# A change to a kernel

A Trainium2 kernel in raw Bass. Each change is traced through the code before it is run; then its result is given, and at the end why.

## The inputs

From the reference program:

~~~python
kernel_name = 'mk_gnn_resnorm_d4_gnn_r64_f7ae83'
~~~

The reference program's inputs, by name, type and shape:

~~~text
x: float32 [100000, 128]
src: int32 [50000]
dst: int32 [50000]
edge_attr_3: float32 [50000, 3]
edge_weight: float32 [50000]
L0_gnn_W: float32 [128, 128]
L0_gnn_att: float32 [1, 4, 64]
L0_gnn_bias: float32 [128]
L1_gnn_Wq: float32 [128, 128]
L1_gnn_Wk: float32 [128, 128]
L1_gnn_Wv: float32 [128, 128]
L1_gnn_Wo: float32 [128, 128]
L2_gnn_W0: float32 [128, 128]
L2_gnn_b0: float32 [128]
L2_gnn_W1: float32 [128, 128]
L2_gnn_b1: float32 [128]
L3_gnn_W_up0: float32 [32, 32]
L3_gnn_W_up1: float32 [32, 32]
L3_gnn_mlp_w0: float32 [8, 64]
L3_gnn_mlp_b0: float32 [64]
L3_gnn_mlp_w1: float32 [64, 64]
L3_gnn_mlp_b1: float32 [64]
L3_gnn_mlp_w2: float32 [64, 128]
L3_gnn_mlp_b2: float32 [128]
L3_gnn_W_out0: float32 [64, 32]
L3_gnn_W_out1: float32 [64, 32]
~~~

## The kernel

This version passes the check below. Parts that the changes do not touch are left out, as marked.

~~~python
from contextlib import ExitStack
import concourse.bass as bass
from concourse import mybir
ALU = mybir.AluOpType
ACT = mybir.ActivationFunctionType
F32 = mybir.dt.float32
I32 = mybir.dt.int32
P = 128
N = 100000
E = 50000
D = 128
HEADS = 4
# ... lines 13 to 17 left out
G = 8
SUPER = P * G
NSUPER = -(-N // SUPER)
LAST = N - SUPER
BUFS = 4
ITEMS = NSUPER
EIGHTS = CHUNKS // 8
PER_BUF = [-(-(ITEMS - u) // BUFS) for u in range(BUFS)]
# ... lines 26 to 33 left out
assert CHUNKS == 4 * ITEMS and EP >= E and N < PAD_ID
# ... lines 35 to 72 left out
def pipeline(engine, *parts, first=0, last=None):
    latest = max(lag for _, lag in parts)
    last = ITEMS + latest if last is None else last
    start = max(1 + -(-latest // BUFS) + 1, -(-first // BUFS))
    end = min(last, ITEMS) // BUFS
    def slot(t, u):
        for f, lag in parts:
            v = u - lag
            if not isinstance(t, int) or 0 <= BUFS * t + v < ITEMS:
                f(t + v // BUFS, v % BUFS)
    for q in range(first, start * BUFS):
        slot(q // BUFS, q % BUFS)
    with engine.Fori(start, end) as t:
        for u in range(BUFS):
            slot(t, u)
    for q in range(end * BUFS, last):
        slot(q // BUFS, q % BUFS)
def is_item(t, u, item):
    return isinstance(t, int) and BUFS * t + u == item
def node_rows(table, t, u):
    base = LAST if is_item(t, u, ITEMS - 1) else t * (BUFS * SUPER) + u * SUPER
# ... lines 94 to 96 left out
def four(tile, t, u):
    return tile[:, bass.ds(4 * BUFS * t + 4 * u, 4)]
# ... lines 99 to 102 left out
def prepare(nc, A, T, K):
    with ExitStack() as ctx:
# ... lines 105 to 185 left out
        def _(act):
# ... lines 187 to 192 left out
            for tile, name in [(K["bias0"], "L0_gnn_bias"), (K["b0"], "L2_gnn_b0"), (K["b1"], "L2_gnn_b1"), (K["mb2"], "L3_gnn_mlp_b2")]:
                act.dma_start(tile[:], A[name].rearrange("(a d) -> a d", a=1).broadcast_to([P, D])).then_inc(w_loaded, 16)
# ... lines 195 to 313 left out
def sort_and_scores(nc, A, T, K):
    with ExitStack() as ctx:
# ... lines 316 to 320 left out
        tp = ps("tp", [P, G, P])
# ... lines 322 to 342 left out
        turned = sem("turned")
# ... lines 344 to 349 left out
        def _(pool):
            pool.iota(place[:], pattern=[[1, SORTF]], base=0, channel_multiplier=SORTF).then_inc(place_ready, 1)
            def gather(t, u):
                wait_item(pool, gathered, t, u, 4, 64)
                wait_item(pool, xd_stored, t, u, 4, 16)
                pool.tensor_copy(ring[u][:], four(K["dst_idx"], t, u)).then_inc(ring_ready[u], 1)
# ... lines 356 to 362 left out
        def _(dve):
# ... lines 364 to 392 left out
            def turn_blocks(now):
                turns.append(now)
                dve.sem_inc(records_ready, 1)
                dve.wait_ge(turned, len(turns))
# ... lines 397 to 417 left out
        def _(pe):
            def turn(t, u):
                pe.wait_ge(x_loaded[u], 16 * t + 16)
                wait_item(pe, x_copied, t, u, 1)
                for g in range(G):
                    tr = pe.transpose(tp[:, g, :], x[u][:, g, :], K["ident"][:])
                tr.then_inc(x_turned[u], 1)
            def score(t, u):
                pe.wait_ge(x_copied[u], t + 1)
                wait_item(pe, s_ready, t, u, 2)
                for g in range(G):
                    mm = pe.matmul(sps[u % 2][:, g, 0:8], xT[u % 2][:, g, :], K["wa"][:], start=True, stop=True)
                mm.then_inc(scored[u], 1)
            before, more, place_now = 44, 8, 0
            for n, now in enumerate(turns):
# ... lines 433 to 440 left out
                tr.then_inc(turned, 1)
            pipeline(pe, (turn, 0), (score, 1), first=place_now)
        @block.scalar
        def _(act):
            def copy(t, u):
                act.wait_ge(x_turned[u], t + 1)
                wait_item(act, scored, t, u, 2)
                act.copy(xT[u % 2][:], tp[:]).then_inc(x_copied[u], 1)
            def take(t, u):
                act.wait_ge(scored[u], t + 1)
                wait_item(act, s_stored, t, u, 4, 16)
                act.copy(s[u][:], sps[u % 2][:, :, 0:8]).then_inc(s_ready[u], 1)
            pipeline(act, (copy, 0), (take, 2))
        @block.sync
        def _(sp):
# ... lines 456 to 463 left out
            def store_s(t, u):
                sp.wait_ge(s_ready[u], t + 1)
                if is_item(t, u, ITEMS - 1):
                    wait_item(sp, s_stored, t, u, 1, 16)
                sp.dma_start(node_rows(T["scores"], t, u), s[u][:]).then_inc(s_stored[u], 16)
            def zero_agg(t, u):
                if is_item(t, u, ITEMS - 1):
# ... lines 471 to 509 left out
def find_segments(dve, link, turner, seg, ids):
# ... lines 511 to 520 left out
    for col, row in [(ids[:, 0:1], seg["r_first"]), (ids[:, F - 1:F], seg["r_end"]), (seg["fullcol"][:], seg["r_full"])]:
        turn_by_vector(dve, turner, lambda scr: dve.tensor_copy(scr[:, 0:H], col.broadcast_to([P, H])))
# ... lines 523 to 574 left out
def gat_softmax(nc, A, T, K):
    with ExitStack() as ctx:
# ... lines 577 to 598 left out
        x_loaded, x_used, o_zeroed, o_stored = sems("x_loaded"), sems("x_used"), sem("o_zeroed"), sems("o_stored")
        norm = norm_of(sb, sems, K["eps"], y * 2, [tile[:, :, 0:D] for tile in o] * 2, width=G, bufs=2)
# ... lines 601 to 609 left out
        def _(sp):
# ... lines 611 to 618 left out
            def store_o(t, u):
                sp.wait_ge(norm["normed"][u], t + 1)
                if is_item(t, u, ITEMS - 1):
                    wait_item(sp, o_stored, t, u, 1, 16)
                sp.dma_start(node_rows(T["x1"], t, u), o[u % 2][:]).then_inc(o_stored[u], 16)
            pipeline(sp, (load_x, 0), (store_w, 2), (store_o, 3))
            for u in range(BUFS):
                sp.wait_ge(w_stored[u], 16 * PER_BUF[u])
                sp.wait_ge(o_stored[u], 16 * PER_BUF[u])
        @block.vector
        def _(dve):
# ... lines 630 to 635 left out
            def fill_ring(t, u):
                wait_item(dve, gathered, t, u, 4, 128)
                dve.tensor_copy(ring[u][:, 0, :], four(src_idx, t, u))
                dve.tensor_copy(ring[u][:, 1, :], four(dst_idx, t, u)).then_inc(ring_ready[u], 1)
# ... lines 640 to 643 left out
            def add_bias(t, u):
                dve.wait_ge(wp_ready[u], t + 1)
                wait_item(dve, w_stored, t, u, 4, 16)
                dve.tensor_tensor(w[u][:], wp[:], K["mb2"][:].unsqueeze(1).broadcast_to([P, 4, D]), ALU.add).then_inc(w_ready[u], 1)
            def shift_x(t, u):
                dve.wait_ge(x_loaded[u], 16 * t + 16)
                wait_item(dve, norm["normed"], t, u, 2)
# ... lines 651 to 655 left out
            pipeline(dve, (fill_ring, 0), (shift_x, 1), (lambda t, u: norm_scale(norm, dve, t, u), 2), (add_bias, 2), (take_rows, 4))
# ... lines 657 to 677 left out
            def give_rows(t, u):
                wait_item(dve, scattered, t, u, 4, 64)
                dve.tensor_copy(row_o[u][:], four_each(al, t, u).rearrange("p h j -> p j h"))
                dve.tensor_copy(out_ring[u][:], four(edge_idx, t, u)).then_inc(out_ready[u], 1)
            pipeline(dve, (give_rows, 0))
        @block.scalar
        def _(act):
# ... lines 685 to 688 left out
            def second(t, u):
# ... lines 690 to 693 left out
            pipeline(act, (first, 0), (second, 1), (lambda t, u: norm_root(norm, act, t, u), 1),
                     (lambda t, u: norm_apply(norm, act, t, u, o_stored), 2))
            act.wait_ge(shifted, 1)
            nc.scalar.activation(al[:], al[:], ACT.Exp).then_inc(ex_ready, 1)
            nc.scalar.activation(mx[:], mx[:], ACT.Exp, scale=-1.0).then_inc(ex_ready, 1)
        @block.tensor
        def _(pe):
            def first(t, u):
                wait_item(pe, h1_done, t, u, 1)
                for j in range(4):
                    mm = pe.matmul(hp1[:, j, :], K["m0g"][:, (4 * u + j) % 8, :], radial_block(K, t, u), start=True, stop=True)
                mm.then_inc(h1_ready[u], 1)
            def second(t, u):
# ... lines 707 to 710 left out
            def third(t, u):
                pe.wait_ge(h2_done[u], t + 1)
                wait_item(pe, w_ready, t, u, 1)
                for j in range(4):
                    mm = pe.matmul(wp[:, j, :], h2[u % 2][:, j, :], K["m2"][:], start=True, stop=True)
                mm.then_inc(wp_ready[u], 1)
            pipeline(pe, (first, 0), (second, 1), (third, 2))
            turn_by_tensor(pe, turner, K["ident"])
        @block.gpsimd
        def _(pool):
# ... lines 721 to 729 left out
            def scatter(t, u):
# ... lines 731 to 736 left out
            pipeline(pool, (scatter, 0))
# ... lines 738 to 740 left out
def gat_sums(nc, A, T, K):
    with ExitStack() as ctx:
# ... lines 743 to 749 left out
        turned = [ps(f"turned{i}", [P, 4, P]) for i in range(2)]
# ... lines 751 to 772 left out
        def _(dve):
# ... lines 774 to 784 left out
            for h in each:
                dve.wait_ge(rows_turned, h + 1)
                dve.tensor_copy(K["totB"][:, h, :].rearrange("p (r b) -> p b r", b=4), turned[h % 2][:, :, 0:quarter]).then_inc(rows_taken, 1)
            dve.wait_ge(roots_ready, 1)
            dve.reciprocal(K["dinvB"][:], K["dsqrtB"][:])
        @block.scalar
        def _(act):
            act.wait_ge(rows_taken, HEADS + 1)
            act.activation(K["dsqrtB"][:], K["totB"][:, HEADS, :], ACT.Sqrt, bias=K["one"][:, 0:1]).then_inc(roots_ready, 1)
        @block.tensor
        def _(pe):
            turn_by_tensor(pe, turner, K["ident"])
            pe.wait_ge(rows_loaded, 16 * (HEADS + 1))
            for h in each:
                if h >= 2:
                    pe.wait_ge(rows_taken, h - 1)
                for b in range(4):
                    tr = pe.transpose(turned[h % 2][:, b, :], rows[:, h, b * P:(b + 1) * P], K["ident"][:])
                tr.then_inc(rows_turned, 1)
    end_stage(nc, owned)
def over_rows(vector):
    return vector[:].unsqueeze(1).broadcast_to([P, G, D])
def over_columns(scalars):
    return scalars.unsqueeze(2).broadcast_to([P, G, D])
def norm_of(sb, sems, eps, y, o, width=G, root_degree=None, bufs=BUFS):
    norm = {"y": y, "o": o, "eps": eps, "root_degree": root_degree, "width": width, "bufs": bufs}
    for name, shape in [("stats", [P, width, 6]), ("diff", [P, width]), ("mv", [P, width, 2]), ("sd", [P, width]),
                        ("rs", [P, width]), ("nb", [P, width])]:
        norm[name] = [sb(f"{name}{u}", shape) for u in range(BUFS)]
    for name in ("stats_ready", "root_ready", "scale_ready", "normed", "chain", "weighted"):
        norm[name] = sems(f"norm_{name}")
# ... lines 816 to 830 left out
def norm_root(norm, act, t, u):
    act.wait_ge(norm["stats_ready"][u], t + 1)
    act.activation(norm["sd"][u][:], norm["mv"][u][:, :, 1], ACT.Sqrt, bias=norm["eps"][:, 0:1], scale=1.0 / D).then_inc(norm["root_ready"][u], 1)
def norm_scale(norm, dve, t, u):
    dve.wait_ge(norm["root_ready"][u], t + 1)
    wait_item(dve, norm["normed"], t, u, 4)
    if norm["root_degree"] is not None:
        dve.tensor_tensor(norm["sd"][u][:], norm["sd"][u][:], norm["root_degree"](t, u), ALU.mult).then_inc(norm["weighted"][u], 1)
        dve.wait_ge(norm["weighted"][u], t + 1)
    dve.reciprocal(norm["rs"][u][:], norm["sd"][u][:]).then_inc(norm["chain"][u], 1)
    dve.wait_ge(norm["chain"][u], 4 * t + 4)
    dve.scalar_tensor_tensor(out=norm["nb"][u][:], in0=norm["mv"][u][:, :, 0], scalar=-0.5, in1=norm["rs"][u][:],
                             op0=ALU.mult, op1=ALU.mult).then_inc(norm["scale_ready"][u], 1)
def norm_apply(norm, act, t, u, stored, by=16):
    act.wait_ge(norm["scale_ready"][u], t + 1)
    wait_item(act, stored, t, u, norm["bufs"], by)
    for g in range(norm["width"]):
        ac = act.activation(norm["o"][u][:, g, :], norm["y"][u][:, g, :], ACT.Identity,
                            bias=norm["nb"][u][:, g:g + 1], scale=norm["rs"][u][:, g:g + 1])
    ac.then_inc(norm["normed"][u], 1)
def move_nodes(sp, load, table, tiles, ready, stored):
    def store(t, u):
        sp.wait_ge(ready[u], t + 1)
        if is_item(t, u, ITEMS - 1):
            wait_item(sp, stored, t, u, 1, 16)
        sp.dma_start(node_rows(table, t, u), tiles[u][:]).then_inc(stored[u], 16)
    pipeline(sp, (load, 0), (store, 5))
    for u in range(BUFS):
        sp.wait_ge(stored[u], 16 * PER_BUF[u])
def first_layer(nc, A, T, K):
    with ExitStack() as ctx:
# ... lines 862 to 867 left out
        tp = [ps(f"tp{v}", [P, 4, P]) for v in range(2)]
        hp = [ps(f"hp{v}", [P, 4, D]) for v in range(2)]
        loaded, turned, copied, multiplied = sems("loaded"), sems("turned"), sems("copied"), sems("multiplied")
        scaled, used, stored, scattered = sems("scaled"), sems("used"), sems("stored"), sems("scattered")
        ring_ready, o_zeroed = sems("ring_ready"), sem("o_zeroed")
        norm = norm_of(sb, sems, K["eps"], y, [tile[:, :, 0:D] for tile in o], width=4)
        block = ctx.enter_context(nc.Block())
        @block.sync
        def _(sp):
            def load(t, u):
                wait_item(sp, used, t, u, 4)
                wait_item(sp, turned, t, u, 4)
                sp.dma_start(x[u][:], edge_rows(T["xdst"], t, u)).then_inc(loaded[u], 16)
            def store(t, u):
                sp.wait_ge(norm["normed"][u], t + 1)
                sp.dma_start(edge_rows(T["x1dst"], t, u), o[u][:, :, 0:D]).then_inc(stored[u], 16)
            pipeline(sp, (load, 0), (store, 5))
# ... lines 885 to 887 left out
        def _(pe):
            def turn(t, u):
                pe.wait_ge(loaded[u], 16 * t + 16)
                wait_item(pe, copied, t, u, 2)
                for j in range(4):
                    tr = pe.transpose(tp[u % 2][:, j, :], x[u][:, j, :], K["ident"][:])
                tr.then_inc(turned[u], 1)
            def multiply(t, u):
                pe.wait_ge(copied[u], t + 1)
                wait_item(pe, used, t, u, 2)
                for j in range(4):
                    mm = pe.matmul(hp[u % 2][:, j, :], xT[u % 2][:, j, :], K["wh"][:], start=True, stop=True)
                mm.then_inc(multiplied[u], 1)
            pipeline(pe, (turn, 0), (multiply, 1))
        @block.scalar
        def _(act):
            def copy(t, u):
                act.wait_ge(turned[u], t + 1)
                wait_item(act, multiplied, t, u, 2)
                act.copy(xT[u % 2][:], tp[u % 2][:]).then_inc(copied[u], 1)
            def apply(t, u):
                wait_item(act, scattered, t, u, 4, 64)
                norm_apply(norm, act, t, u, stored)
            act.wait_ge(o_zeroed, BUFS)
            pipeline(act, (copy, 0), (lambda t, u: norm_root(norm, act, t, u), 2), (apply, 3))
        @block.vector
        def _(dve):
            def multiply(t, u):
                dve.wait_ge(multiplied[u], t + 1)
                wait_item(dve, norm["normed"], t, u, 4)
                dve.tensor_tensor(y[u][:].rearrange("p j (a c) -> p j a c", a=HEADS),
                                  hp[u % 2][:].rearrange("p j (a c) -> p j a c", a=HEADS),
                                  four_each(K["totB"], t, u)[:, 0:HEADS].rearrange("p a j -> p j a").unsqueeze(3).broadcast_to([P, 4, HEADS, HC]),
                                  ALU.mult)
                dve.tensor_tensor(x[u][:], x[u][:], K["bias0"][:].unsqueeze(1).broadcast_to([P, 4, D]), ALU.add).then_inc(scaled[u], 1)
            def add(t, u):
# ... lines 924 to 927 left out
                dve.tensor_copy(ring[u][:], four(K["scat_idx"], t, u)).then_inc(ring_ready[u], 1)
# ... lines 929 to 933 left out
            pipeline(dve, (multiply, 0), (lambda t, u: norm_scale(norm, dve, t, u), 1), (add, 0))
        @block.gpsimd
        def _(pool):
            def scatter(t, u):
                pool.wait_ge(ring_ready[u], t + 1)
                pool.wait_ge(norm["normed"][u], t + 1)
# ... lines 940 to 943 left out
            pipeline(pool, (scatter, 0))
# ... lines 945 to 947 left out
def final_layer(nc, A, T, K, out):
    with ExitStack() as ctx:
# ... lines 950 to 955 left out
        norm = norm_of(sb, sems, K["eps"], y, o)
        block = ctx.enter_context(nc.Block())
        @block.sync
        def _(sp):
            def load(t, u):
# ... lines 961 to 963 left out
            move_nodes(sp, load, out, o, norm["normed"], stored)
        @block.vector
        def _(dve):
            def add(t, u):
                dve.wait_ge(loaded[u], 32 * t + 32)
                wait_item(dve, norm["normed"], t, u, 4)
# ... lines 970 to 972 left out
            pipeline(dve, (add, 0), (lambda t, u: norm_scale(norm, dve, t, u), 1))
        @block.scalar
        def _(act):
            pipeline(act, (lambda t, u: norm_root(norm, act, t, u), 0), (lambda t, u: norm_apply(norm, act, t, u, stored), 1))
    end_stage(nc, owned)
def gcn_nodes(nc, T, K, name, z_table, weight, bias, out_table, x_table=None):
    normed = x_table is not None
    with ExitStack() as ctx:
# ... lines 981 to 985 left out
        x = [sb(f"x{u}", [P, G, D]) for u in range(BUFS)] if normed else None
        xs = [sb(f"xs{u}", [P, 4, D]) for u in range(BUFS)]
        ring = [sb(f"ring{u}", [P, 4], I32) for u in range(BUFS)]
        tp = [ps(f"tp{v}", [P, G, P]) for v in range(2)]
        hp = [ps(f"hp{v}", [P, G, D]) for v in range(2)]
        loaded, turned, copied = sems("loaded"), sems("turned"), sems("copied")
        multiplied, taken, ready, stored = sems("multiplied"), sems("taken"), sems("ready"), sems("stored")
        x_loaded, x_scaled, x_used = sems("x_loaded"), sems("x_scaled"), sems("x_used")
        ring_ready, gathered, xs_stored = sems("ring_ready"), sems("gathered"), sems("xs_stored")
        norm = norm_of(sb, sems, K["eps"], y, o) if normed else None
        done = norm["normed"] if normed else ready
        block = ctx.enter_context(nc.Block())
        @block.sync
        def _(sp):
            def load(t, u):
                wait_item(sp, turned, t, u, 4)
                sp.dma_start(z[u][:], node_rows(z_table, t, u)).then_inc(loaded[u], 16)
                if normed:
                    wait_item(sp, x_used, t, u, 4)
                    sp.dma_start(x[u][:], node_rows(x_table, t, u)).then_inc(x_loaded[u], 16)
            def store_xs(t, u):
                sp.wait_ge(gathered[u], 64 * t + 64)
                sp.dma_start(edge_rows(T["xsrc"], t, u), xs[u][:]).then_inc(xs_stored[u], 16)
            def store(t, u):
                sp.wait_ge(done[u], t + 1)
# ... lines 1011 to 1017 stand in the diff
        @block.tensor
        def _(pe):
            def turn(t, u):
                pe.wait_ge(loaded[u], 16 * t + 16)
                wait_item(pe, copied, t, u, 2)
                for g in range(G):
                    tr = pe.transpose(tp[u % 2][:, g, :], z[u][:, g, :], K["ident"][:])
                tr.then_inc(turned[u], 1)
            def multiply(t, u):
                pe.wait_ge(copied[u], t + 1)
                wait_item(pe, taken, t, u, 2)
                for g in range(G):
                    mm = pe.matmul(hp[u % 2][:, g, :], uT[u % 2][:, g, :], weight[:], start=True, stop=True)
                mm.then_inc(multiplied[u], 1)
            pipeline(pe, (turn, 0), (multiply, 1))
        @block.scalar
        def _(act):
            def copy(t, u):
                act.wait_ge(turned[u], t + 1)
                wait_item(act, multiplied, t, u, 2)
                act.copy(uT[u % 2][:], tp[u % 2][:]).then_inc(copied[u], 1)
            def activate(t, u):
                act.wait_ge(taken[u], t + 1)
                wait_item(act, stored, t, u, 4, 16)
                for g in range(G):
                    ac = act.activation(o[u][:, g, :], y[u][:, g, :], ACT.Relu,
                                        scale=K["dinv"][:, bass.ds(BUFS * t + u, 1), g])
                ac.then_inc(ready[u], 1)
            if normed:
                pipeline(act, (copy, 0), (lambda t, u: norm_root(norm, act, t, u), 2),
                         (lambda t, u: norm_apply(norm, act, t, u, stored), 3))
            else:
                pipeline(act, (copy, 0), (activate, 2))
        @block.vector
        def _(dve):
            def fill_ring(t, u):
                wait_item(dve, gathered, t, u, 4, 64)
                dve.tensor_copy(ring[u][:], four(K["src_idx"], t, u)).then_inc(ring_ready[u], 1)
            def take(t, u):
                dve.wait_ge(multiplied[u], t + 1)
                wait_item(dve, done, t, u, 4)
                for g in range(G):
                    st = dve.scalar_tensor_tensor(out=y[u][:, g, :], in0=hp[u % 2][:, g, :],
                                                  scalar=K["dinv"][:, bass.ds(BUFS * t + u, 1), g], in1=bias[:],
                                                  op0=ALU.mult, op1=ALU.add)
                st.then_inc(taken[u], 1)
            def add(t, u):
                dve.wait_ge(taken[u], t + 1)
                dve.wait_ge(x_scaled[u], t + 1)
                dve.scalar_tensor_tensor(out=y[u][:], in0=y[u][:], scalar=0.0, in1=x[u][:],
                                         op0=ALU.max, op1=ALU.add).then_inc(x_used[u], 1)
# ... lines 1069 to 1077 stand in the diff
                pool.wait_ge(ring_ready[u], t + 1)
                wait_item(pool, xs_stored, t, u, 4, 16)
                pool.nop(nofuse=True)
                for j in range(4):
                    pool.indirect_dma_start(xs[u][:, j, :], None, z_table,
                                            bass.IndirectOffsetOnAxis(ring[u][:, j:j + 1], 0)).then_inc(gathered[u], 16)
            def scale(t, u):
                pool.wait_ge(x_loaded[u], 16 * t + 16)
                pool.tensor_tensor(x[u][:], x[u][:], over_columns(node_scalars(K["dsqrt"], t, u)), ALU.mult).then_inc(x_scaled[u], 1)
            if normed:
                pipeline(pool, (scale, 0), (gather, 0))
            else:
                pipeline(pool, (gather, 0))
    end_stage(nc, owned)
def gcn_first_nodes(nc, A, T, K):
    gcn_nodes(nc, T, K, "g0", T["z2"], K["w0"], K["b0"], T["z1"])
def gcn_second_nodes(nc, A, T, K):
    gcn_nodes(nc, T, K, "g1", T["z1"], K["w1"], K["b1"], T["x3"], T["z2"])
def attention_scores(nc, A, T, K):
    with ExitStack() as ctx:
        sb, ps, sem, sems, owned = stage_makers(nc, ctx, "asc")
        xs = [sb(f"xs{u}", [P, 4, ROW1]) for u in range(BUFS)]
# ... lines 1100 to 1108 left out
        x_loaded, rooted, o_stored = sems("x_loaded"), sems("rooted"), sems("o_stored")
        norm = norm_of(sb, sems, K["quarter_eps"], [tile[:, :, 0:D] for tile in x], o,
                       root_degree=lambda t, u: node_scalars(K["dsqrt"], t, u))
        tp = [ps(f"tp{v}", [P, 4, P]) for v in range(2)]
        qp = [ps(f"qp{v}", [P, 4, D]) for v in range(2)]
        sT = ps("sT", [P, 4, P])
        loaded, ring_ready, gathered, turned, copied = sems("loaded"), sems("ring_ready"), sems("gathered"), sems("turned"), sems("copied")
# ... lines 1116 to 1119 left out
        def _(pool):
            def gather(t, u):
                pool.wait_ge(ring_ready[u], t + 1)
                wait_item(pool, dotted, t, u, 4)
                wait_item(pool, stored, t, u, 4, 16)
                pool.nop(nofuse=True)
                for j in range(4):
                    pool.indirect_dma_start(xs[u][:, j, :], None, T["x1"],
                                            bass.IndirectOffsetOnAxis(ring[u][:, j:j + 1], 0)).then_inc(gathered[u], 16)
            pipeline(pool, (gather, 0))
        @block.sync
        def _(sp):
            def store(t, u):
                sp.wait_ge(gathered[u], 64 * t + 64)
                sp.dma_start(edge_rows(T["xsrc"], t, u), xs[u][:, :, 0:D]).then_inc(stored[u], 16)
            def load(t, u):
                wait_item(sp, turned, t, u, 4)
                sp.dma_start(xd[u][:], edge_rows(T["x1dst"], t, u)).then_inc(loaded[u], 16)
            def load_nodes(t, u):
                wait_item(sp, norm["normed"], t, u, 4)
                sp.dma_start(x[u][:], node_rows(T["x1"], t, u)).then_inc(x_loaded[u], 16)
            def store_nodes(t, u):
                sp.wait_ge(norm["normed"][u], t + 1)
# ... lines 1143 to 1149 stand in the diff
            sp.dma_start(T["w"].rearrange("(r f) -> r f", f=4 * P), rows[0:CHUNKS // 4].rearrange("p b i -> p (b i)")).then_inc(rows_stored, 16)
            sp.wait_ge(rows_stored, 16)
            for u in range(BUFS):
                sp.wait_ge(stored[u], 16 * PER_BUF[u])
        @block.tensor
        def _(pe):
            def turn(t, u):
                pe.wait_ge(loaded[u], 16 * t + 16)
                wait_item(pe, copied, t, u, 2)
                for j in range(4):
                    tr = pe.transpose(tp[u % 2][:, j, :], xd[u][:, j, :], K["ident"][:])
                tr.then_inc(turned[u], 1)
            def multiply(t, u):
                pe.wait_ge(copied[u], t + 1)
                wait_item(pe, dotted, t, u, 2)
                for j in range(4):
                    mm = pe.matmul(qp[u % 2][:, j, :], xdT[u % 2][:, j, :], K["wqk"][:], start=True, stop=True)
                mm.then_inc(multiplied[u], 1)
            pipeline(pe, (turn, 0), (multiply, 0))
            pe.wait_ge(all_scored, 1)
            for b in range(4):
                tr = pe.transpose(sT[0:CHUNKS // 4, b, :], scores[:].rearrange("p (r b) -> p b r", b=4)[:, b, :], K["ident"][:])
            tr.then_inc(scores_turned, 1)
        @block.scalar
        def _(act):
            def copy(t, u):
                act.wait_ge(turned[u], t + 1)
                wait_item(act, multiplied, t, u, 2)
                act.copy(xdT[u % 2][:], tp[u % 2][:]).then_inc(copied[u], 1)
            def root(t, u):
                act.wait_ge(x_loaded[u], 16 * t + 16)
# ... lines 1181 to 1187 stand in the diff
                wait_item(dve, gathered, t, u, 4, 64)
                dve.tensor_copy(ring[u][:], four(K["src_idx"], t, u)).then_inc(ring_ready[u], 1)
            def dot(t, u):
                dve.wait_ge(multiplied[u], t + 1)
                dve.wait_ge(gathered[u], 64 * t + 64)
                wait_item(dve, kept, t, u, 4)
                for j in range(4):
                    dt = dve.tensor_tensor_reduce(prod[u][:, j, :], qp[u % 2][:, j, :], xs[u][:, j, 0:D], 1.0, 0.0, ALU.mult, ALU.add,
                                                  four_scores[u][:, j:j + 1])
                dt.then_inc(dotted[u], 1)
                dve.wait_ge(dotted[u], t + 1)
                dve.tensor_copy(four(scores, t, u), four_scores[u][:]).then_inc(kept[u], 1)
            def measure(t, u):
                dve.wait_ge(x_loaded[u], 16 * t + 16)
                norm_measure(norm, dve, t, u)
# ... lines 1203 to 1209 stand in the diff
            for u in range(BUFS):
                dve.wait_ge(kept[u], PER_BUF[u])
            dve.sem_inc(all_scored, 1)
            dve.wait_ge(scores_turned, 1)
            dve.tensor_copy(rows[0:CHUNKS // 4], sT[0:CHUNKS // 4]).then_inc(rows_ready, 1)
    end_stage(nc, owned)
def attention_softmax(nc, A, T, K):
    with ExitStack() as ctx:
        sb, ps, sem, sems, owned = stage_makers(nc, ctx, "asm")
        e = sb("e", [P, CHUNKS])
        run = sb("run", [P, CHUNKS])
        top = sb("top", [P, CHUNKS])
        tot = sb("tot", [P, CHUNKS])
        rows = sb("rows", [P, 4, P])
        wp = ps("wp", [P, 4, P])
        turner = turner_of(sb, ps, sem)
        loaded, chain_v, shifted, ex_ready = sem("loaded"), sem("chain_v"), sem("shifted"), sem("ex_ready")
        w_ready, w_stored, rows_loaded, rows_turned = sem("w_ready"), sem("w_stored"), sem("rows_loaded"), sem("rows_turned")
        block = ctx.enter_context(nc.Block())
        quarter = CHUNKS // 4
# ... lines 1230 to 1264 left out
def edge_layer(nc, T, K, name, mode, self_table, out_dst, out_table):
    attn, normed = mode == "attention", mode != "first"
    weight, bias = (K["w0"], K["b0"]) if mode == "first" else (K["w1"], K["b1"])
    with ExitStack() as ctx:
        sb, ps, sem, sems, owned = stage_makers(nc, ctx, name)
        xs = [sb(f"xs{u}", [P, 4, D]) for u in range(BUFS)]
        own = [sb(f"own{u}", [P, 4, D]) for u in range(BUFS)]
        drow = [sb(f"drow{u}", [P, 4, P]) for u in range(BUFS)]
        same = [sb(f"same{u}", [P, 4, P]) for u in range(BUFS)]
# ... lines 1274 to 1278 left out
        x2 = [sb(f"x2{u}", [P, 4, D]) for u in range(BUFS)] if mode == "second" else None
        uT = [sb(f"uT{v}", [P, 4, P]) for v in range(2)]
        op = [ps(f"op{v}", [P, 4, P]) for v in range(2)]
        tp = [ps(f"tp{v}", [P, 4, P]) for v in range(2)]
        hp = [ps(f"hp{v}", [P, 4, D]) for v in range(2)]
        row_loaded, xs_loaded, own_loaded, x2_loaded = sems("row_loaded"), sems("xs_loaded"), sems("own_loaded"), sems("x2_loaded")
        masked, turned, u_copied, multiplied = sems("masked"), sems("turned"), sems("u_copied"), sems("multiplied")
        reduced, copied, combined, taken = sems("reduced"), sems("copied"), sems("combined"), sems("taken")
        x2_scaled, x2_used, ready, sring_ready = sems("x2_scaled"), sems("x2_used"), sems("ready"), sems("sring_ready")
        scattered, stored, zero_set = sems("scattered"), sems("stored"), sem("zero_set")
        norm = norm_of(sb, sems, K["eps"], y, o, width=4,
                       root_degree=(lambda t, u: four(K["dsqrtB"], t, u)) if attn else None) if normed else None
        done = norm["normed"] if normed else ready
        block = ctx.enter_context(nc.Block())
        @block.sync
        def _(sp):
            def load(t, u):
                wait_item(sp, masked, t, u, 4)
                sp.dma_start(drow[u][:], T["ids"][1:2, bass.ds(t * (4 * BUFS * P) + u * 4 * P, 4 * P)].broadcast_to([P, 4 * P])).then_inc(row_loaded[u], 16)
                wait_item(sp, reduced, t, u, 4, 4)
                sp.dma_start(xs[u][:], edge_rows(T["xsrc"], t, u)).then_inc(xs_loaded[u], 16)
                if attn:
                    wait_item(sp, combined, t, u, 4)
                else:
                    wait_item(sp, turned, t, u, 4)
                sp.dma_start(own[u][:], edge_rows(self_table, t, u)).then_inc(own_loaded[u], 16)
                if mode == "second":
                    wait_item(sp, x2_used, t, u, 4)
                    sp.dma_start(x2[u][:], edge_rows(T["z2dst"], t, u)).then_inc(x2_loaded[u], 16)
            def store(t, u):
                sp.wait_ge(done[u], t + 1)
                sp.dma_start(edge_rows(out_dst, t, u), o[u][:]).then_inc(stored[u], 16)
            pipeline(sp, (load, 0), (store, 6))
            for u in range(BUFS):
                sp.wait_ge(stored[u], 16 * PER_BUF[u])
        @block.gpsimd
        def _(pool):
            def scatter(t, u):
                pool.wait_ge(sring_ready[u], t + 1)
                pool.wait_ge(done[u], t + 1)
                pool.nop(nofuse=True)
# ... lines 1320 to 1338 stand in the diff
                    pe.wait_ge(masked[u], t + 1)
                    pe.wait_ge(xs_loaded[u], 16 * t + 16)
                for j in range(4):
                    sums = op[j % 2][:, 0, :]
                    if attn:
# ... lines 1344 to 1349 stand in the diff
                        wait_item(pe, copied, t, u, 1, 4)
                    before = out[u][:, j - 1, :] if j else out[(u - 1) % BUFS][:, 3, :]
                    pe.matmul(sums, carry[u][:, j, :], before, start=False, stop=True).then_inc(reduced[u], 1)
            def turn(t, u):
                pe.wait_ge(combined[u], t + 1)
                wait_item(pe, u_copied, t, u, 2)
                for j in range(4):
                    tr = pe.transpose(tp[u % 2][:, j, :], own[u][:, j, :], K["ident"][:])
                tr.then_inc(turned[u], 1)
            def multiply(t, u):
                pe.wait_ge(u_copied[u], t + 1)
                wait_item(pe, taken, t, u, 2)
                for j in range(4):
                    mm = pe.matmul(hp[u % 2][:, j, :], uT[u % 2][:, j, :], weight[:], start=True, stop=True)
# ... lines 1364 to 1370 stand in the diff
        def _(act):
            def copy_u(t, u):
                act.wait_ge(turned[u], t + 1)
                if attn:
                    wait_item(act, reduced, t, u, 2, 4)
                else:
                    wait_item(act, multiplied, t, u, 2)
                act.copy(uT[u % 2][:], tp[u % 2][:]).then_inc(u_copied[u], 1)
            def copy_out(t, u):
                wait_item(act, combined, t, u, 4)
                for j in range(4):
                    act.wait_ge(reduced[u], 4 * t + j + 1)
                    act.copy(out[u][:, j, :], op[j % 2][:, 0, :]).then_inc(copied[u], 1)
            def activate(t, u):
                act.wait_ge(taken[u], t + 1)
                wait_item(act, scattered, t, u, 4, 64)
                wait_item(act, stored, t, u, 4, 16)
                for j in range(4):
                    ac = act.activation(o[u][:, j, :], y[u][:, j, :], ACT.Relu, scale=K["dinvB"][:, bass.ds(4 * BUFS * t + 4 * u + j, 1)])
                ac.then_inc(ready[u], 1)
            def root(t, u):
                norm_root(norm, act, t, u)
            def apply(t, u):
# ... lines 1394 to 1400 stand in the diff
                pipeline(act, (copy_out, 0), (copy_u, 1), (activate, 4))
        @block.vector
        def _(dve):
            def masks(t, u):
                dve.wait_ge(row_loaded[u], 16 * t + 16)
                wait_item(dve, reduced, t, u, 4, 4)
                chunk = 4 * BUFS * t + 4 * u
                for j in range(4):
                    key = K["dstB"][:, bass.ds(chunk + j, 1)]
                    if attn:
                        dve.tensor_scalar(same[u][:, j, :], drow[u][:, j, :], key, K["wB"][:, bass.ds(chunk + j, 1)],
                                          ALU.is_equal, ALU.mult)
                    else:
                        dve.tensor_scalar(same[u][:, j, :], drow[u][:, j, :], key, None, ALU.is_equal)
                    mk = dve.tensor_scalar(carry[u][:, j, :], drow[u][:, j, :], K["carry_key"][:, bass.ds(chunk + j, 1)],
                                           None, ALU.is_equal)
                mk.then_inc(masked[u], 1)
            def fill_ring(t, u):
                wait_item(dve, scattered, t, u, 4, 64)
                dve.tensor_copy(sring[u][:], four(K["scat_idx"], t, u)).then_inc(sring_ready[u], 1)
            def combine(t, u):
                dve.wait_ge(copied[u], 4 * t + 4)
                dve.wait_ge(own_loaded[u], 16 * t + 16)
                if attn:
                    wait_item(dve, done, t, u, 4)
                    dve.scalar_tensor_tensor(out=y[u][:], in0=own[u][:], scalar=2.0, in1=out[u][:],
                                             op0=ALU.mult, op1=ALU.add).then_inc(combined[u], 1)
                    dve.wait_ge(combined[u], t + 1)
                    norm_measure(norm, dve, t, u)
                else:
                    dve.tensor_tensor(own[u][:], own[u][:], out[u][:], ALU.add).then_inc(combined[u], 1)
            def take(t, u):
                dve.wait_ge(multiplied[u], t + 1)
                wait_item(dve, done, t, u, 4)
                for j in range(4):
                    st = dve.scalar_tensor_tensor(out=y[u][:, j, :], in0=hp[u % 2][:, j, :],
# ... lines 1437 to 1445 stand in the diff
                dve.scalar_tensor_tensor(out=y[u][:], in0=y[u][:], scalar=0.0, in1=x2[u][:],
                                         op0=ALU.max, op1=ALU.add).then_inc(x2_used[u], 1)
                dve.wait_ge(x2_used[u], t + 1)
                norm_measure(norm, dve, t, u)
            def scale(t, u):
# ... lines 1451 to 1457 stand in the diff
                pipeline(dve, (masks, 0), (fill_ring, 4), (combine, 1), (take, 3))
    end_stage(nc, owned)
def second_layer(nc, A, T, K):
    edge_layer(nc, T, K, "ats", "attention", T["x1dst"], T["z2dst"], T["z2"])
def gcn_first_edges(nc, A, T, K):
    edge_layer(nc, T, K, "gs0", "first", T["z2dst"], T["z1dst"], T["z1"])
def gcn_second_edges(nc, A, T, K):
    edge_layer(nc, T, K, "gs1", "second", T["z1dst"], T["x3dst"], T["x3"])
def edge_sums(nc, T, K, name, mode, source):
    mace, attn = mode == "messages", mode == "attention"
    turning = mace or attn
    with ExitStack() as ctx:
        sb, ps, sem, sems, owned = stage_makers(nc, ctx, name)
        xs = [sb(f"xs{u}", [P, 4, D]) for u in range(BUFS)]
        drow = [sb(f"drow{u}", [P, 4, P]) for u in range(BUFS)]
        same = [sb(f"same{u}", [P, 4, P]) for u in range(BUFS)]
        carry = [sb(f"carry{u}", [P, 4, P]) for u in range(BUFS)]
        out = [sb(f"out{u}", [P, 4, D]) for u in range(BUFS)]
        gring = [sb(f"gring{u}", [P, 4], I32) for u in range(BUFS)]
        sring = [sb(f"sring{u}", [P, 4], I32) for u in range(BUFS)]
        op = [ps(f"op{v}", [P, 4, P]) for v in range(2)]
        parts = 2 if mace else 1
        if turning:
            sumT = [sb(f"sumT{v}", [P, parts, 4, P]) for v in range(2)]
            tp = [ps(f"tp{v}", [P, parts, 4, P]) for v in range(2 // parts)]
# ... lines 1483 to 1498 left out
        def _(sp):
            def load(t, u):
                wait_item(sp, masked, t, u, 4)
                sp.dma_start(drow[u][:], T["ids"][1:2, bass.ds(t * (4 * BUFS * P) + u * 4 * P, 4 * P)].broadcast_to([P, 4 * P])).then_inc(row_loaded[u], 16)
                if attn:
                    wait_item(sp, sums_turned, t, u, 4)
                    sp.dma_start(xs[u][:], edge_rows(T["xsrc"], t, u)).then_inc(gathered[u], 16)
# ... lines 1506 to 1508 left out
            pipeline(sp, (load, 0))
        @block.gpsimd
        def _(pool):
            def gather(t, u):
# ... lines 1513 to 1518 left out
                for j in range(4):
                    pool.indirect_dma_start(xs[u][:, j, :], None, source,
                                            bass.IndirectOffsetOnAxis(gring[u][:, j:j + 1], 0)).then_inc(gathered[u], 16)
            def scatter(t, u):
# ... lines 1523 to 1528 left out
            if attn:
                pipeline(pool, (scatter, 0))
            else:
                pipeline(pool, (gather, 0), (scatter, 3 if mace else 2))
# ... lines 1533 to 1535 left out
        def _(pe):
            def turn_x(t, u):
                pe.wait_ge(gathered[u], 64 * t + 64)
                wait_item(pe, x_copied, t, u, 1)
                for j in range(4):
                    tr = pe.transpose(xtp[:, j, :], xs[u][:, j, :], K["ident"][:])
                tr.then_inc(x_turned[u], 1)
            def project(t, u):
                pe.wait_ge(x_copied[u], t + 1)
                wait_item(pe, msg_ready, t, u, 2)
                for j in range(4):
                    mm = pe.matmul(up[u % 2][:, j, :], xsT[u % 2][:, j, :], K["wup"][:], start=True, stop=True)
                mm.then_inc(up_ready[u], 1)
            def turn_sums(t, u):
                pe.wait_ge(masked[u], t + 1)
                if mace:
                    pe.wait_ge(msg_ready[u], t + 1)
                else:
                    pe.wait_ge(gathered[u], 16 * t + 16)
                wait_item(pe, sums_copied, t, u, len(tp))
                for a in range(parts):
                    for j in range(4):
                        rows = msg[u][:, j, a * D:(a + 1) * D] if mace else xs[u][:, j, :]
                        mm = pe.matmul(tp[u % len(tp)][:, a, j, :], rows, same[u][:, j, :], start=True, stop=True)
                mm.then_inc(sums_turned[u], 1)
            def reduce(t, u):
                pe.wait_ge(masked[u], t + 1)
                if turning:
# ... lines 1564 to 1566 left out
                for j in range(4):
# ... lines 1568 to 1571 left out
                    elif attn:
                        pe.matmul(o, sumT[u % 2][:, 0, j, :], K["wvo"][:], start=True, stop=False)
                    else:
                        pe.matmul(o, same[u][:, j, :], xs[u][:, j, :], start=True, stop=False)
# ... lines 1576 to 1582 left out
            if mace:
                pipeline(pe, (reduce, 2), (turn_sums, 1), (turn_x, 0), (project, 0))
            elif attn:
                pipeline(pe, (turn_sums, 0), (reduce, 1))
            else:
                pipeline(pe, (reduce, 0))
        @block.scalar
        def _(act):
            def copy_x(t, u):
                act.wait_ge(x_turned[u], t + 1)
                wait_item(act, up_ready, t, u, 2)
                act.copy(xsT[u % 2][:], xtp[:]).then_inc(x_copied[u], 1)
            def copy_sums(t, u):
                act.wait_ge(sums_turned[u], t + 1)
                wait_item(act, reduced, t, u, 2, 4)
                act.copy(sumT[u % 2][:], tp[u % len(tp)][:]).then_inc(sums_copied[u], 1)
            def copy_out(t, u):
                wait_item(act, scattered, t, u, 4, 64)
                for j in range(4):
                    act.wait_ge(reduced[u], 4 * t + j + 1)
                    act.copy(out[u][:, j, :], op[j % 2][:, 0, :]).then_inc(copied[u], 1)
            if mace:
                pipeline(act, (copy_out, 2), (copy_sums, 1), (copy_x, 0))
            elif attn:
                pipeline(act, (copy_sums, 0), (copy_out, 1))
            else:
                pipeline(act, (copy_out, 0))
        @block.vector
        def _(dve):
            def fill_ring(t, u):
                wait_item(dve, gathered, t, u, 4, 64)
                dve.tensor_copy(gring[u][:], four(K["src_idx"], t, u)).then_inc(ring_ready[u], 1)
            def masks(t, u):
                wait_item(dve, scattered, t, u, 4, 64)
                dve.tensor_copy(sring[u][:], four(K["scat_idx"], t, u)).then_inc(sring_ready[u], 1)
# ... lines 1618 to 1620 left out
                for j in range(4):
                    key = K["dstB"][:, bass.ds(chunk + j, 1)]
                    if attn:
                        dve.tensor_scalar(same[u][:, j, :], drow[u][:, j, :], key, K["wB"][:, bass.ds(chunk + j, 1)],
                                          ALU.is_equal, ALU.mult)
                    else:
                        dve.tensor_scalar(same[u][:, j, :], drow[u][:, j, :], key, None, ALU.is_equal)
# ... lines 1628 to 1630 left out
            def messages(t, u):
# ... lines 1632 to 1638 left out
                axes = K["rhatB"][:, :, bass.ds(4 * BUFS * t + 4 * u, 4)].rearrange("p c j -> p j c").unsqueeze(3).broadcast_to([P, 4, 3, MUL])
                dve.tensor_tensor(m[:, :, 0], w[:, :, 0], v[:, :, 0], ALU.mult)
                link(dve.tensor_tensor(ws[u][:], w[:, :, 1], v[:, :, 0], ALU.mult))
                dve.tensor_tensor(m[:, :, 2:5], ws[u][:].unsqueeze(2).broadcast_to([P, 4, 3, MUL]), axes, ALU.mult)
                dve.tensor_tensor(m[:, :, 5:8], w[:, :, 2].unsqueeze(2).broadcast_to([P, 4, 3, MUL]), v[:, :, 1:4], ALU.mult)
# ... lines 1644 to 1648 left out
            if mace:
                pipeline(dve, (fill_ring, 0), (masks, 3), (messages, 4))
            elif attn:
                pipeline(dve, (masks, 0))
            else:
                pipeline(dve, (fill_ring, 0), (masks, 3))
# ... lines 1655 to 1657 left out
def radial_basis(nc, A, T, K):
    with ExitStack() as ctx:
# ... lines 1660 to 1672 left out
        def _(sp):
            for g in range(8):
                chunks = T["ew"].rearrange("a (t g i) -> a g t i", g=8, i=P)[:, g]
                sp.dma_start(r[NB * g:NB * (g + 1)], chunks.broadcast_to([NB, EIGHTS, P])).then_inc(loaded, 16)
# ... lines 1677 to 1695 left out
        def _(act):
            flat = r[0:rows].rearrange("p t i -> p (t i)")
            act.wait_ge(clipped, 1)
            act.activation(flat, flat, ACT.Square, bias=center[0:rows, 0:1], scale=float(NB - 1)).then_inc(squared, 1)
            act.wait_ge(squared, 1)
            act.activation(flat, flat, ACT.Exp, scale=-0.5).then_inc(expd, 1)
# ... lines 1702 to 1728 left out
def kept(sb):
    K = {}
# ... lines 1731 to 1746 left out
    K["dinvB"], K["dsqrtB"] = sb("dinvB", [P, CHUNKS]), sb("dsqrtB", [P, CHUNKS])
# ... lines 1748 to 1755 left out
        K = kept(stage_makers(nc, ctx, "kept")[0])
# ... lines 1757 to 1780 left out
~~~

## The check

Each version is built for the chip and then run in the instruction-level simulator with its race detector on. The run must end, and the outputs must be finite and agree with the reference within bounds. A version can fail by a data race, a semaphore race, a deadlock, NaN or inf, wrong values, a read of memory that it has not written, or a refusal by the build. The simulator fills memory that was never written with NaN and refuses most reads of bytes that still belong to an earlier tile.

## Change 1, to the kernel above

~~~diff
--- before.py
+++ after.py
@@ -1011,7 +1011,7 @@
                 if is_item(t, u, ITEMS - 1):
                     wait_item(sp, stored, t, u, 1, 16)
                 sp.dma_start(node_rows(out_table, t, u), o[u][:]).then_inc(stored[u], 16)
-            pipeline(sp, (load, 0), (store_xs, 2), (store, 5))
+            pipeline(sp, (load, 0), (store_xs, 3), (store, 5))
             for u in range(BUFS):
                 sp.wait_ge(xs_stored[u], 16 * PER_BUF[u])
                 sp.wait_ge(stored[u], 16 * PER_BUF[u])
@@ -1069,9 +1069,9 @@
                 dve.wait_ge(x_used[u], t + 1)
                 norm_measure(norm, dve, t, u)
             if normed:
-                pipeline(dve, (fill_ring, 0), (take, 0), (lambda t, u: norm_scale(norm, dve, t, u), 1), (add, 0))
+                pipeline(dve, (fill_ring, 0), (take, 2), (lambda t, u: norm_scale(norm, dve, t, u), 3), (add, 2))
             else:
-                pipeline(dve, (fill_ring, 0), (take, 0))
+                pipeline(dve, (fill_ring, 0), (take, 2))
         @block.gpsimd
         def _(pool):
             def gather(t, u):
@@ -1143,7 +1143,7 @@
                 if is_item(t, u, ITEMS - 1):
                     wait_item(sp, o_stored, t, u, 1, 16)
                 sp.dma_start(node_rows(T["z2"], t, u), o[u][:]).then_inc(o_stored[u], 16)
-            pipeline(sp, (load, 0), (load_nodes, 0), (store, 2), (store_nodes, 3))
+            pipeline(sp, (load, 0), (load_nodes, 0), (store, 3), (store_nodes, 4))
             for u in range(BUFS):
                 sp.wait_ge(o_stored[u], 16 * PER_BUF[u])
             sp.wait_ge(rows_ready, 1)
@@ -1181,7 +1181,7 @@
                 act.activation(K["dsqrt"][:, bass.ds(BUFS * t + u, 1), :], x[u][:, :, D:D + 1].rearrange("p g a -> p a g"),
                                ACT.Sqrt, bias=K["one"][:, 0:1]).then_inc(rooted[u], 1)
                 norm_root(norm, act, t, u)
-            pipeline(act, (copy, 0), (root, 0), (lambda t, u: norm_apply(norm, act, t, u, o_stored), 1))
+            pipeline(act, (copy, 0), (root, 1), (lambda t, u: norm_apply(norm, act, t, u, o_stored), 2))
         @block.vector
         def _(dve):
             def fill_ring(t, u):
@@ -1203,7 +1203,7 @@
             def scale(t, u):
                 dve.wait_ge(rooted[u], t + 1)
                 norm_scale(norm, dve, t, u)
-            pipeline(dve, (fill_ring, 0), (measure, 0), (scale, 1), (dot, 3))
+            pipeline(dve, (fill_ring, 0), (measure, 1), (scale, 2), (dot, 3))
             for u in range(BUFS):
                 dve.wait_ge(rooted[u], PER_BUF[u])
             dve.reciprocal(K["dinv"][:], K["dsqrt"][:])
@@ -1320,19 +1320,30 @@
                 for j in range(4):
                     pool.indirect_dma_start(out_table, bass.IndirectOffsetOnAxis(sring[u][:, j:j + 1], 0), o[u][:, j, :], None,
                                             bounds_check=N - 1, oob_is_err=False).then_inc(scattered[u], 16)
-            pipeline(pool, (scatter, 0))
+            def scale_x2(t, u):
+                pool.wait_ge(x2_loaded[u], 16 * t + 16)
+                pool.tensor_tensor(x2[u][:], x2[u][:], four(K["dsqrtB"], t, u).unsqueeze(2).broadcast_to([P, 4, D]), ALU.mult).then_inc(x2_scaled[u], 1)
+            if mode == "second":
+                pipeline(pool, (scale_x2, 0), (scatter, 5))
+            else:
+                pipeline(pool, (scatter, 0))
             for u in range(BUFS):
                 pool.wait_ge(scattered[u], 64 * PER_BUF[u])
         @block.tensor
         def _(pe):
-            def turn_sums(t, u):
+            def can_turn_sums(t, u):
                 pe.wait_ge(masked[u], t + 1)
                 pe.wait_ge(xs_loaded[u], 16 * t + 16)
                 wait_item(pe, u_copied, t, u, 2)
-                for j in range(4):
-                    mm = pe.matmul(tp[u % 2][:, j, :], xs[u][:, j, :], same[u][:, j, :], start=True, stop=True)
-                mm.then_inc(turned[u], 1)
+            def turn_sums(t, u, j):
+                mm = pe.matmul(tp[u % 2][:, j, :], xs[u][:, j, :], same[u][:, j, :], start=True, stop=True)
+                if j == 3:
+                    mm.then_inc(turned[u], 1)
             def reduce(t, u):
+                after = (t + (u + 1) // BUFS, (u + 1) % BUFS)
+                turning = attn and not is_item(t, u, ITEMS - 1)
+                if turning:
+                    can_turn_sums(*after)
                 if attn:
                     pe.wait_ge(u_copied[u], t + 1)
                 else:
@@ -1344,6 +1355,8 @@
                         pe.matmul(sums, uT[u % 2][:, j, :], K["wvo"][:], start=True, stop=False)
                     else:
                         pe.matmul(sums, same[u][:, j, :], xs[u][:, j, :], start=True, stop=False)
+                    if turning:
+                        turn_sums(*after, j)
                     if j:
                         pe.wait_ge(copied[u], 4 * t + j)
                     else:
@@ -1364,7 +1377,10 @@
                 mm.then_inc(multiplied[u], 1)
             pe.wait_ge(zero_set, 1)
             if attn:
-                pipeline(pe, (turn_sums, 0), (reduce, 1))
+                can_turn_sums(0, 0)
+                for j in range(4):
+                    turn_sums(0, 0, j)
+                pipeline(pe, (reduce, 0))
             else:
                 pipeline(pe, (reduce, 0), (turn, 1), (multiply, 2))
         @block.scalar
@@ -1394,7 +1410,7 @@
                 wait_item(act, scattered, t, u, 4, 64)
                 norm_apply(norm, act, t, u, stored)
             if attn:
-                pipeline(act, (root, 2), (copy_u, 0), (copy_out, 1), (apply, 3))
+                pipeline(act, (copy_out, 1), (copy_u, 0), (root, 3), (apply, 4))
             elif normed:
                 pipeline(act, (root, 4), (copy_out, 0), (copy_u, 1), (apply, 5))
             else:
@@ -1437,9 +1453,6 @@
                                                   scalar=K["dinvB"][:, bass.ds(4 * BUFS * t + 4 * u + j, 1)], in1=bias[:],
                                                   op0=ALU.mult, op1=ALU.add)
                 st.then_inc(taken[u], 1)
-                if normed:
-                    dve.wait_ge(x2_loaded[u], 16 * t + 16)
-                    dve.tensor_tensor(x2[u][:], x2[u][:], four(K["dsqrtB"], t, u).unsqueeze(2).broadcast_to([P, 4, D]), ALU.mult).then_inc(x2_scaled[u], 1)
             def add(t, u):
                 dve.wait_ge(x2_scaled[u], t + 1)
                 dve.wait_ge(taken[u], t + 1)
@@ -1451,7 +1464,7 @@
                 norm_scale(norm, dve, t, u)
             dve.memset(out[BUFS - 1][:, 3, :], 0.0).then_inc(zero_set, 1)
             if attn:
-                pipeline(dve, (masks, 0), (fill_ring, 3), (scale, 2), (combine, 1))
+                pipeline(dve, (masks, 0), (fill_ring, 4), (scale, 3), (combine, 2))
             elif normed:
                 pipeline(dve, (masks, 0), (fill_ring, 4), (combine, 1), (take, 3), (scale, 4), (add, 3))
             else:
~~~

### Trace

1. The diff, hunk by hunk.
 - `gcn_nodes` sync: `store_xs` lag 2→3 (`xs`, `gathered`, `xs_stored`).
 - `gcn_nodes` vector: `take` lag 0→2 in both modes; `add` 0→2 and `norm_scale` 1→3 in the normed mode (`hp`, `y`, `x`, `mv`).
 - `attention_scores` sync: `store` 3, `store_nodes` 4. Scalar: `root` 1, `norm_apply` 2. Vector: `measure` 1, `scale` 2, `dot` stays 3.
 - `edge_layer` gpsimd: new `scale_x2`, scatter lag 5 in mode "second". The vector block that did that product goes.
 - `edge_layer` tensor, attention mode: `turn_sums` of the next item is interleaved into `reduce` (banks `tp`, `op`).
 - `edge_layer` scalar and vector, attention mode: new order and lags.

2. `gcn_nodes`, cycle check. n is the slot. SP runs `load(n)`, `store_xs(n-3)`, `store(n-5)`. `load(n)` needs `turned` of n-4 and `x_used` of n-4. The latter is in DVE slot n-2, which runs fill(n-2), take(n-4), scale(n-5), add(n-4). Take(n-4) needs `multiplied(n-4)`, PE slot n-3, which waits `copied(n-4)` and `taken(n-6)`. Scale(n-5) needs `root_ready(n-5)`, ACT slot n-3, which runs copy(n-3), root(n-5), apply(n-6). Root(n-5) needs the measure in DVE slot n-3. Every arrow goes back in slots or to an earlier part of a slot.

3. Does the later `store_xs` starve the gather? `gather(n)` waits `xs_stored` of n-4, SP slot n-1. That slot needs `gathered(n-4)` and `load(n-1)`, whose `x_used(n-5)` lies in DVE slot n-3, behind fill(n-3) needing `gathered(n-7)`. No cycle. In the plain mode, activate(n-2) needs take(n-2) in DVE slot n, which needs PE slot n-1 and ACT slot n-4. That is clear too.

4. Buffers there. `hp[u % 2]`: `wait_item(pe, taken, t, u, 2)` holds the rewrite until the read. `y[u]`, and with it `mv`: `wait_item(dve, done, t, u, 4)`. `x[u]`: reload behind `x_used`. The counter `chain` is per u, and measure(t), scale(t), measure(t+1) keep their order because scale(n) is one slot after add(n), so `4 * t + 4` still names the same increments.

5. `attention_scores`. DVE slot n: fill(n), measure(n-1), scale(n-2), dot(n-3). ACT slot n: copy(n), root(n-1), apply(n-2). Root(n-1) needs measure(n-1), before scale in DVE slot n. Scale(n-2) needs root(n-2), ACT slot n-1. PE multiply(n) waits `dotted(n-2)`, DVE slot n+1, which first needs scale(n-1), thus root(n-1) in ACT slot n, behind copy(n). Copy(n) needs turn(n), ahead of multiply(n) on PE, and `multiplied(n-2)`. Is that a ring? No: nothing in it asks for multiply(n) itself.

6. SP there: `load_nodes(n)` needs `normed(n-4)`, ACT slot n-2, and `store_nodes(n-4)` needs the same. Apply(n-2) waits `o_stored(n-6)`, SP slot n-2, which needs ACT slot n-4. `store(n-3)` serves `gather(n+1)`, one SP slot earlier than load(n+1) and independent of it. The `x` tile stays held until `normed`, so the later root and measure read live bytes. The final `rooted` waits still stand before the reciprocal of `dsqrt`.

7. `scale_x2`. Writers of `x2[u]`: the DMA, then Pool after `pool.wait_ge(x2_loaded[u], 16 * t + 16)`, then `add` reads after `dve.wait_ge(x2_scaled[u], t + 1)`; the reload waits `x2_used`. The removed wait on `x2_loaded` moved along with the product, and `x2_scaled` has one incrementer per item. Operands are `x2` and `dsqrtB`, both SBUF (the Trainium skill on PSUM bars GPSIMD only from PSUM). Each Q7 core touches only its own partitions, so the no-barrier warning between Pool instructions does not bite: the scatter reads other tiles, behind `done` and `sring_ready`.

8. Can Pool now lock up by order? Slot n: scale_x2(n), scatter(n-5). scale_x2(n) needs SP load(n), thus `x2_used(n-4)`, DVE slot n-1. That slot has fill(n-5), needing `scattered(n-9)`, Pool slot n-4, and scale(n-5), needing root(n-5), ACT slot n-1 after apply(n-7) with `scattered(n-11)`. Scatter(n-5) needs apply(n-5), ACT slot n, which needs scale(n-5) and copy_out(n), with masks and loads of n already possible. Loop bounds: start = 1+2+1 = 4, end = 98//4 = 24, tail 96..102, guarded by the item test. It closes.

9. PE in attention mode, first trips. `can_turn_sums(0, 0)` waits `masked[0]>=1` and `xs_loaded[0]>=16`; four matmuls fill `tp[0]`, `turned[0]`=1. ACT slot 0 runs copy_u(0). Reduce(0): item 1's masks and loads, then `u_copied[0]>=1`. Each j then starts `op[j % 2]`, writes `tp[1]`, waits `copied` (from j=1 on), and adds the carry. At j=3 `turned[1]`=1.
 Middle, u=3: `after` is (t+1, 0), so `masked[0] >= t+2`; at t=23 that is item 96. Item 97 (t=24, u=1) is an int in the tail, so `turning` is false there, and nothing asks for item 98.

10. Does the interleave break the open group? `sums` starts in `op[j % 2]` and `tp` is a separate tile; each is 4·128·4 = 2048 bytes, one full bank. The Trainium skill on PSUM says `first_mm` clears bits over the output's own bank, so the `start=True` into `tp` leaves the `op` bits standing. Op reuse is as before: the start at j=0 follows the previous item's `copied` 4t+3 wait, j=1 follows the all-four wait, j=2 follows `copied` of j=0.

11. Tile reuse with the earlier turn. `tp[(n+1)%2]` is rewritten only after `u_copied(n-1)`, the last read of that bank. `uT[n%2]` is rewritten after `reduced(n-2)`. `same`, `carry` and `xs` are refilled after all four `reduced` of n-4, later in PE order than their turn; MATMULs complete in program order per the Trainium skill on TensorE. The carry's `masked(n)` was waited in `can_turn_sums(n)` on the same queue.

12. Attention cycle. ACT slot n: copy_out(n-1), copy_u(n), root(n-3), apply(n-4). DVE slot n: masks(n), fill(n-4), scale(n-3), combine(n-2). Reduce(n-1) needs masks(n), first in DVE slot n, whose previous slot needs root(n-4), ACT slot n-1. Copy_u(n) gets `turned(n)` from inside reduce(n-1), whose `copied` waits are fed by copy_out(n-1) ahead of it. Root(n-3) needs combine(n-3), DVE slot n-1; apply(n-4) needs scale(n-4), DVE slot n-1. SP load(n) needs `combined(n-4)`, DVE slot n-2; store(n-6) needs ACT slot n-2. No ring.
 `combine` waits `done` of n-4 before rewriting `y` and `mv`; `copy_out` waits `combined` of n-4 before rewriting `out`.

13. Weighing. No fault was met. The riskiest new access is the early `turn_sums` write into `tp[(n+1)%2]`, closed by `wait_item(pe, u_copied, t, u, 2)`; next is Pool's in-place `x2`, closed by `x2_scaled`. The bodies of `wait_item` and `norm_measure` are left out, but their use is unchanged. The forecast is a pass.

Verdict before the run: it passes the check (chance of passing: 88 in 100).

### Result

The version passed the check.

## Why change 1 passed

A near version deadlocked:

~~~text
DeadlockException: Deadlock detected!
simulate(): machine quiescent with 38 timeline(s) still parked — deadlock:
  core 0 I-10973: parked on SemWait { wait: SyncWait { sync_type: semaphore, id: 132, ant_name: Some("ats_reduced0"), wait_mode: sem_ge_imm, wait_value: Some(4), wait_reg: None }, receive_overhead_ns: 0 }
  core 0 I-11211: parked on SemWait { wait: SyncWait { sync_type: semaphore, id: 160, ant_name: Some("ats_sring_ready0"), wait_mode: sem_ge_imm, wait_value: Some(1), wait_reg: None }, receive_overhead_ns: 8 }
[cut]
~~~

From that version to this one:

~~~diff
--- before.py
+++ after.py
@@ -1411,5 +1411,5 @@
                 norm_apply(norm, act, t, u, stored)
             if attn:
-                pipeline(act, (copy_u, 0), (copy_out, 1), (root, 3), (apply, 4))
+                pipeline(act, (copy_out, 1), (copy_u, 0), (root, 3), (apply, 4))
             elif normed:
                 pipeline(act, (root, 4), (copy_out, 0), (copy_u, 1), (apply, 5))
~~~

The easiest place to break was the order of two ScalarE copies in attention mode. The change puts the four `turn_sums` matmuls of the next item inside `reduce`, and only `j == 3` increments `turned`. Before that, at `j` = 1, PE runs `pe.wait_ge(copied[u], 4 * t + j)`. So `turned[1]` cannot arrive until `copy_out` of item 0 has copied. In this version `(copy_out, 1), (copy_u, 0)` issues `copy_out(n-1)` before `copy_u(n)`, so the `copied` increments come before ScalarE waits on `turned`.

The near version has `(copy_u, 0), (copy_out, 1)`. In slot 1 `copy_u(1)` waits `turned[1]`>=1, while `reduce` of item 0 holds at `copied[0]`>=1 with `reduced[0]` at 1. The message shows `ats_reduced0` awaited at 4, likely the sync load of item 4, and `ats_sring_ready0` at 1, likely Pool's first scatter: VectorE is held at `combine(0)`, before its slot-4 `fill_ring`. These are victims of the ring.

The kernel before the change had the copies in the near version's order, but its PE ran `(turn_sums, 0), (reduce, 1)`, so `turned` came before `reduce`. The deciding rule comes from the code: waits on one queue block what follows.

The trace in hindsight. The forecast was right. Step 12 decided it: `copy_u(n)` gets `turned(n)` "from inside reduce(n-1), whose `copied` waits are fed by copy_out(n-1) ahead of it", which is the arrangement that the near version reverses. Step 13 names the early `tp` write as the riskiest access and does not name the ScalarE order; the near run shows that order was the tighter spot. The bodies of `wait_item` and `norm_measure` are left out, so steps 4 and 13, and every step that counts through `wait_item`, lean on their unseen lines. The pass settles, in the simulator, the doubts over `tp`, `x2` and the new lags. No chip run is shown.

To carry over. When the next item's producer is interleaved into the current item's loop, check that the consuming engine issues the step releasing the loop's inner waits before its wait on the signal incremented at the loop's end.
